# A change to a kernel

A Trainium2 kernel in raw Bass for eight cores. Each change is traced through the code before it is run; then its result is given, and at the end why.

## The inputs

From the reference program:

~~~python
kernel_name = 'mk_decoder_postln_d2_seqx_r8_7922b2'
~~~

The reference program's inputs, by name, type and shape, before any split over the cores:

~~~text
x: float32 [4, 256, 256]
itok_BxS_13_99985: int32 [4, 256]
ctx_2048: float32 [4, 256, 256]
pos_BxS2: int32 [4, 256]
itok_BxS_4096_4607: int32 [4, 256]
L0_attn_W_in: float32 [256, 1024]
L0_attn_conv_w: float32 [512, 1, 3]
L0_attn_conv_b: float32 [512]
L0_attn_W_x: float32 [512, 160]
L0_attn_W_dt: float32 [128, 512]
L0_attn_b_dt: float32 [512]
L0_attn_A_log: float32 [512, 16]
L0_attn_D: float32 [512]
L0_attn_W_out: float32 [512, 256]
L0_ffn_in_gamma: float32 [256]
L0_ffn_in_beta: float32 [256]
L0_ffn_agg_w: float32 [256, 256]
L0_ffn_agg_b: float32 [256]
L0_ffn_pn_gamma: float32 [256]
L0_ffn_pn_beta: float32 [256]
L0_ffn_d1_w: float32 [256, 1024]
L0_ffn_d1_b: float32 [1024]
L0_ffn_d2_w: float32 [1024, 256]
L0_ffn_d2_b: float32 [256]
L0_ffn_bc_w: float32 [256, 256]
L0_ffn_bc_b: float32 [256]
L0_ffn_gate_w: float32 [256, 256]
L0_ffn_gate_b: float32 [256]
L0_ffn_out_gamma: float32 [256]
L0_ffn_out_beta: float32 [256]
L1_attn_in_proj_w: float32 [10304, 256]
L1_attn_conv_w: float32 [6144, 1, 4]
L1_attn_conv_b: float32 [6144]
L1_attn_dt_bias: float32 [64]
L1_attn_A_log: float32 [64]
L1_attn_D: float32 [64]
L1_attn_norm_w: float32 [4096]
L1_attn_out_proj_w: float32 [256, 4096]
L1_xattn_Wq: float32 [2048, 256]
L1_xattn_Wk: float32 [512, 256]
L1_xattn_Wv: float32 [512, 256]
L1_xattn_Wo: float32 [256, 2048]
L1_xattn_q_norm_w: float32 [128]
L1_xattn_k_norm_w: float32 [128]
L1_ffn_router_weight: float32 [8, 256]
L1_ffn_gate_up_proj: float32 [8, 352, 256]
L1_ffn_down_proj: float32 [8, 256, 176]
L1_ffn_sh_gate_w: float32 [704, 256]
L1_ffn_sh_up_w: float32 [704, 256]
L1_ffn_sh_down_w: float32 [256, 704]
L1_ffn_shared_gate_w: float32 [1, 256]
~~~

## The kernel

This version passes the check below. Parts that the changes do not touch are left out, as marked.

~~~python
from contextlib import ExitStack
import numpy as np
import concourse.bass as bass
from concourse import mybir
F32 = mybir.dt.float32
F32R = mybir.dt.float32r
BF16 = mybir.dt.bfloat16
I32 = mybir.dt.int32
U32 = mybir.dt.uint32
ALU = mybir.AluOpType
ACT = mybir.ActivationFunctionType
AX = mybir.AxisListType
P = 128
CORES = 8
BATCH, SEQ, DM = 4, 256, 256
PAIR = CORES // BATCH
TOK = SEQ
# ... lines 18 to 23 stand in the diff
SI = SH * SP
QH, KVH, HD = 16, 4, 128
REP = QH // KVH
NE, IM, ISH = 8, 176, 704
FH = 1024
K_STEPS = 4
# ... lines 30 to 46 left out
class Link:
    def __init__(self, eng, sem):
        self.eng, self.sem, self.n = eng, sem, 0
    def mark(self, ins):
        self.n = self.n + 1
        return ins.then_inc(self.sem, 1)
    def wait(self, but=0):
        self.eng.wait_ge(self.sem, self.n - but)
    def __call__(self, ins):
        self.mark(ins)
        self.wait()
# ... lines 58 to 61 left out
def rsqrt_seed(v, link, out, half, sign=1):
    magic = 0x5F3759DF - (1 << 22) - (1 << 31 if sign < 0 else 0)
    link(v.tensor_scalar(out.bitcast(I32), half.bitcast(I32), -0.5, float(magic), ALU.mult, ALU.add))
def half_of(v, half, var, eps, scale=1.0):
    return v.tensor_scalar(half, var, 0.5 * scale, 0.5 * eps, ALU.mult, ALU.add)
def rsqrt_on_vector(v, link, out, var, tmp, eps, scale=1.0):
# ... lines 68 to 73 stand in the diff
    rsqrt_seed(v, link, out, half, sign=-1)
    for _ in range(NEWTON):
        for c in each:
            link.wait(but=n - 1)
            link.mark(v.scalar_tensor_tensor(out=part[:, c], in0=out[:, c], scalar=half[:, c], in1=out[:, c], op0=ALU.mult, op1=ALU.mult))
        for c in each:
            link.wait(but=n - 1)
            link.mark(v.scalar_tensor_tensor(out=out[:, c], in0=part[:, c], scalar=1.5, in1=out[:, c], op0=ALU.subtract, op1=ALU.mult))
    link.wait()
def rsqrt_wide(v, link, out, half, tmp):
    part, _ = tmp
# ... lines 85 to 87 left out
        link(v.scalar_tensor_tensor(out=part, in0=part, scalar=-1.0, in1=half, op0=ALU.mult, op1=ALU.mult))
        link(v.scalar_tensor_tensor(out=out, in0=part, scalar=1.5, in1=out, op0=ALU.add, op1=ALU.mult))
def rsqrt_through_psum(v, link, out, half, part):
    rsqrt_seed(v, link, out, half)
    for _ in range(NEWTON):
        link(v.scalar_tensor_tensor(out=part, in0=half, scalar=-1.0, in1=out, op0=ALU.mult, op1=ALU.mult))
        link(v.tensor_tensor(part, part, out, ALU.mult))
        link(v.scalar_tensor_tensor(out=out, in0=part, scalar=1.5, in1=out, op0=ALU.add, op1=ALU.mult))
# ... lines 96 to 107 left out
class Shared:
    def __init__(self, nc, ctx, out):
        sb = lambda name, shape, dt=F32: ctx.enter_context(nc.sbuf_tensor(name, shape, dt))
        self.nc, self.ctx, self.out = nc, ctx, out
        self.stored = self.sem("stored")
        self.all = Tokens(sb, "x", NT, parts=True)
        self.own = Tokens(sb, "own", 1, parts=False)
        self.ahead_loaded = {stage: self.sem(f"ahead_{stage}") for stage in Ahead.STAGES}
        self.half = sb("half", [P, PAIR])
# ... lines 117 to 125 left out
        self.half_ident_made = self.sem("half_ident_made")
        self.stats = sb("stats", [P, NT, 6])
# ... lines 128 to 134 stand in the diff
    def bring_in(self, act, function):
        act.activation(self.looked_at[:, self.looks:self.looks + 1], self.ones[:, 0:1], function)
        self.looks = self.looks + 1
# ... lines 138 to 140 left out
    def tmp(self, n, parts=P):
        return [self.rs_tmp[0:parts, k, 0:n] for k in range(2)]
class PostNorm:
    def __init__(self, sh, tag, x, banks, order=(0, 1)):
        self.sh, self.x, self.banks, self.order = sh, x, banks, order[0:x.n]
# ... lines 146 to 151 stand in the diff
    def add_up(self, v, link, t):
        tok, sh = self.x.tok, self.sh
# ... lines 154 to 160 stand in the diff
    def split(self, v):
        for t in range(self.x.n):
            part = (slice(None), slice(None), slice(t * P, (t + 1) * P))
# ... lines 164 to 167 left out
    def vector(self, v, add=None, one_by_one=False):
        sh, tok, n = self.sh, self.x.tok, self.x.n
        link = Link(v, self.link)
        if one_by_one:
            for t in self.order:
                self.add_up(v, link, t)
        else:
            for t in range(n):
                v.wait_ge(self.y_ready, t + 1)
                link.mark(add(t) if add else v.tensor_tensor(tok[:, t, :], tok[:, t, :], sh.psum[:, self.banks[t], 0:DM], ALU.add))
            for t in range(n):
# ... lines 179 to 188 stand in the diff
        pe.wait_ge(self.y_ready, self.x.n)
        self.sh.keep_clock(pe, spare, busy[0])
# ... lines 191 to 193 left out
    def turn(self, pe, t):
        pe.wait_ge(self.normed, self.order.index(t) + 1)
# ... lines 196 to 199 left out
    def wait_feat(self, eng):
        eng.wait_ge(self.x_feat_ready, self.x.n)
# ... lines 202 to 207 stand in the diff
        act.wait_ge(self.turned, self.order.index(t) + 1)
        act.activation(self.x.feat[:, :, t * P:(t + 1) * P],
                       self.sh.psum[:, self.banks[t], 0:DM].rearrange("p (c n) -> p c n", c=KC),
                       ACT.Copy).then_inc(self.x_feat_ready, 1)
# ... lines 212 to 223 left out
def stage_mamba(nc, sh, io):
    with ExitStack() as ctx:
        def sb(name, shape, dt=F32):
            return ctx.enter_context(nc.sbuf_tensor(name, shape, dt))
# ... lines 228 to 243 left out
        s = sh.sem
# ... lines 245 to 253 left out
            "dt_mm", "dt_positive", "abs_made", "log_done", "dt_ready", "dtu_ready"))
        b_loaded = [s(f"m_b_loaded{i}") for i in range(MS // PIECE)]
# ... lines 256 to 261 stand in the diff
        first_made, rest_made, second_made, third_made = (s("m_" + n) for n in (
            "first_made", "rest_made", "second_made", "third_made"))
        sh.kv_hi_made, ctx_hi_made, ctx_lo_made = (s("m_" + n) for n in ("kv_hi_made", "ctx_hi_made", "ctx_lo_made"))
# ... lines 265 to 267 left out
        norm = PostNorm(sh, "m", sh.all, banks=(0, 1))
        psum = sh.psum
# ... lines 270 to 323 left out
            sh.thought.load(sp, io)
        @block.gpsimd
# ... lines 326 to 331 stand in the diff
            def take_first(q):
                w, piece = piece_at(q)
# ... lines 334 to 337 left out
            def read_far_out(n):
# ... lines 339 to 342 left out
                else:
                    pool.wait_ge(summed, FAR[j - 1] + 1)
# ... lines 345 to 360 left out
        def split_late(pool):
            hi, lo = sh.attention.ctx_parts
            sh.experts.wait(pool)
# ... lines 364 to 370 left out
        sh.split_late = split_late
        @block.tensor
        def _(pe):
# ... lines 374 to 412 left out
            for n in range(MS):
# ... lines 414 to 416 left out
                for h, part in enumerate(HALVES):
# ... lines 418 to 426 left out
                    elif h == 1:
                        mm.then_inc(summed, 1)
# ... lines 429 to 438 left out
            for t in range(NT):
                for k in range(MC // 2, MC):
                    mm = output(k, t)
                mm.then_inc(norm.y_ready, 1)
# ... lines 443 to 448 left out
        def _(act):
# ... lines 450 to 452 left out
            def step(m, exists):
                if exists(0):
                    act.wait_ge(proj_done, m + 1)
                    act.activation(acc[:, m, :], psum[:, m, 0:TOK], ACT.Identity, bias=small[:, col["conv_b"]][:, m:m + 1],
                                   scale=small[:, col["conv_w"]][:, 3 * m + 1:3 * m + 2]).then_inc(acc_made, 1)
# ... lines 458 to 462 left out
            act.activation(flat_a, small[:, col["a_log"]], ACT.Exp).then_inc(a_ready, 1)
# ... lines 464 to 467 left out
            for h, part in enumerate(HALVES):
                for m in range(part.start, part.stop):
                    act.wait_ge(dt_mm, m + 1)
                    act.activation(soft[:, m, :], psum[:, m, 0:TOK], ACT.Abs,
                                   bias=small[:, col["b_dt"]][:, m:m + 1]).then_inc(abs_made, 1)
                act.wait_ge(abs_made, part.stop)
                act.activation(soft[:, part, :], soft[:, part, :], ACT.Exp, scale=-1.0).then_inc(ln_ready, 1)
            for h, part in enumerate(HALVES):
                act.wait_ge(ln_ready, h + 1)
                act.activation(soft[:, part, :], soft[:, part, :], ACT.Ln, bias=1.0).then_inc(log_done, 1)
# ... lines 478 to 485 left out
            for n in range(MS):
# ... lines 487 to 495 left out
                if n == 0:
                    sh.thought_up.wait(act)
                if n == SUMS_FROM:
                    sh.thought_down.wait(act)
# ... lines 500 to 509 left out
                act.activation(gate[:, part, :], gate[:, part, :], ACT.Silu).then_inc(gate_done, 1)
            for q in range(PARTED, 2 * PARTED):
# ... lines 512 to 517 stand in the diff
            link = Link(v, v_link)
            w = small[:, col["conv_w"]]
            v.wait_ge(small_loaded, 16)
# ... lines 521 to 527 left out
            sh.thought_small.wait(v)
# ... lines 529 to 551 left out
            flat = lambda tile, slot: tile[:, slot, :, :].rearrange("p m n -> p (m n)")
# ... lines 553 to 563 left out
            def read_out(n):
# ... lines 565 to 567 left out
                if k >= 2:
                    v.wait_ge(summed, near[k - 2] + 1)
                for tiles in [slice(0, MC)] if n < MS - 1 else HALVES:
                    shape = [P, tiles.stop - tiles.start, TOK]
                    v.tensor_tensor(read[:, k % 2, tiles, :], state[:, n % SLOTS, tiles, :],
                                    psum[:, C + k % 2, 0:TOK].unsqueeze(1).broadcast_to(shape), ALU.mult).then_inc(read_ready, 1)
# ... lines 574 to 586 left out
            v.tensor_scalar(th.d2_mean[:, :], th.d2_mean[:, :], 1.0 / DM, None, ALU.mult).then_inc(means_made, 1)
# ... lines 588 to 590 left out
        sh.came = norm
        return block
ROPE = HD // 2
KT = 2 * SEQ // P
NS = KT + REP
NTAB = KT + 1
# ... lines 597 to 602 left out
class Rope:
# ... lines 604 to 607 left out
    def scratch(self, sh, sb):
# ... lines 609 to 614 left out
        self.reduced, self.looked_up, self.minus_made, self.made, self.quarter_made, self.folded = (sh.sem("r_" + n) for n in (
            "reduced", "looked_up", "minus_made", "made", "quarter_made", "folded"))
    def angles(self, v, link):
        arg, pos_f = self.arg, self.pos_f
        shape = [P, NTAB, ROPE]
        self.group.wait(v)
# ... lines 621 to 632 left out
        link(v.scalar_tensor_tensor(out=rem[:, :, :], in0=self.cyc[:, :, :], scalar=-(PI_1, PI_2, PI_3)[part],
                                    in1=(rem if part else self.arg)[:, :, :], op0=ALU.mult, op1=ALU.add))
# ... lines 635 to 660 left out
class Ahead:
    STAGES = ("positions", "ids", "thought_small", "thought_up", "thought_down", "experts", "thought", "attention_split", "ssd_d", "ssd", "attention", "moe")
    def __init__(self, sh, stage, ctx, side=None):
        self.nc, self.ctx, self.side, self.loaded, self.loads = sh.nc, ctx, side, sh.ahead_loaded[stage], []
    def plain(self, name, shape, dt=F32):
        return self.ctx.enter_context(self.nc.sbuf_tensor(name, shape, dt, side=self.side))
    def tile(self, source, shape, spread=False, dt=F32):
# ... lines 668 to 675 left out
    def wait(self, eng):
        eng.wait_ge(self.loaded, 16 * len(self.loads))
# ... lines 678 to 707 left out
    sh.thought_small = Ahead(sh, "thought_small", ctx, side="right")
# ... lines 709 to 713 left out
    sh.ctx_feat, sh.ctx_own = w.tile("ctx_feat", [P, KC, BATCH, SEQ]), w.tile("ctx_own", [P, KC, SEQ])
# ... lines 715 to 724 left out
    late.ctx_val, late.ms = late.plain("a_ctx_val", [P, KVH, NT, HD]), late.plain("a_ms", [P, KVH, NS])
# ... lines 726 to 739 left out
    w.agg_w, w.bc_w, w.gate_w = (w.tile("f_" + n, [P, KC, DM]) for n in ("agg_w", "bc_w", "gate_w"))
# ... lines 741 to 749 left out
class Triple:
    def __init__(self, group, name, raw, k, n):
        self.n = k * n
        flat = lambda t: t[:, :, :].rearrange("p k n -> p (k n)")
        tiles = [group.plain(f"{name}_part{i}", [P, k, n], BF16) for i in range(3)]
        self.rest = flat(raw)
        self.tiles, self.parts = tiles, [flat(t) for t in tiles]
# ... lines 757 to 779 left out
def stage_token_experts(nc, sh, io):
    FC = SEQ // P
    sh.attention_late = ahead_attention(sh, sh.ctx)
    sh.half_ident = sh.ctx.enter_context(nc.sbuf_tensor("half_ident", [P, PAIR, P], F32))
    sh.ssd_ctx = ExitStack()
    sh.ssd = ahead_ssd(sh, sh.ssd_ctx)
    with ExitStack() as ctx:
        def sb(name, shape, dt=F32):
            return ctx.enter_context(nc.sbuf_tensor(name, shape, dt))
# ... lines 789 to 792 left out
        s = sh.sem
        own_ready, v_link = s("e_own_ready"), s("e_v_link")
        came = sh.came
# ... lines 796 to 798 left out
        norm = PostNorm(sh, "e", sh.all, banks=(6, 7), order=(1, 0))
        psum, ctxw = sh.psum, sh.ctx_feat
        steps = [(e, f) for e in range(NEX) for f in range(FC)]
        BANKS, BIAS = 5, th.BIAS
        block = Programs()
        @block.sync
        def _(sp):
            came.wait_feat(sp)
# ... lines 807 to 809 left out
        def _(pool):
            came.wait_feat(pool)
            sh.rope.quarter_turn(pool)
            ssd_constants(pool, sh.ssd, tri, const)
            shape = [P, PAIR, P]
            pool.tensor_tensor(sh.half_ident[:, :, :], sh.ident[:, :].unsqueeze(1).broadcast_to(shape),
                               sh.half[:, :].unsqueeze(2).broadcast_to(shape), ALU.mult).then_inc(sh.half_ident_made, 1)
# ... lines 817 to 819 left out
        def _(pe):
            sh.experts.wait(pe)
# ... lines 822 to 829 left out
            for t in norm.order:
                for j in range(NEX * FC):
                    if t == norm.order[0]:
                        pe.wait_ge(hid_done, j + 1)
                    mm = pe.matmul(psum[:, 6 + t, 0:DM], hid[:, j, t * P:(t + 1) * P], ctxw[:, j % FC, j // FC, :],
                                   start=j == 0, stop=j == NEX * FC - 1)
                mm.then_inc(norm.y_ready, 1)
            norm.turn(pe, norm.order[0])
        @block.scalar
        def _(act):
            for j in range(len(steps)):
# ... lines 841 to 847 stand in the diff
            rope = sh.rope
            wide = lambda e: mask[:, e, :].unsqueeze(1).broadcast_to([P, KC, TOK])
            came.wait_feat(v)
# ... lines 851 to 863 left out
            total = psum[:, BIAS, 3 * FH // P:3 * FH // P + 1]
            link.mark(v.scalar_tensor_tensor(out=th.d2_bias[:, :], in0=total.broadcast_to([P, KC]), scalar=-1.0 / DM,
                                             in1=th.small[:, th.col["d2_b"]], op0=ALU.mult, op1=ALU.add))
            link.mark(v.tensor_scalar(th.d2_bias_mean[:, :], total, 1.0 / DM, None, ALU.mult))
            link(v.tensor_reduce(th.d1_bias[:, :], triples(psum, BIAS, FH // P), AX.X, ALU.add))
# ... lines 869 to 875 stand in the diff
        return block
def stage_thought(nc, sh, io):
    HC = FH // P
    with sh.thought_ctx as ctx:
        def sb(name, shape, dt=F32):
            return ctx.enter_context(nc.sbuf_tensor(name, shape, dt))
        a, x, came = sh.thought, sh.all, sh.came
# ... lines 883 to 885 left out
        cen, sq, u, biased = (sb("f_" + n, [P, KC]) for n in ("cen", "sq", "u", "biased"))
        last_and_beta = sb("f_last_and_beta", [P, KC, 2])
        u_rest, u_parts = sb("f_u_rest", [P, KC]), sb("f_u_parts", [P, KC, 3], BF16)
        sq_sum, thought_sum, mean, dot = (sb("f_" + n, [P, 1]) for n in ("sq_sum", "thought_sum", "mean", "dot"))
        two_rs = sb("f_rs", [P, 2])
        rs, other_rs = two_rs[:, 0:1], two_rs[:, 1:2]
        agg_bias, down = sb("f_agg_bias", [P, KC]), sb("f_down", [P, KC])
        pre, hid, hid_rest, dots = (sb("f_" + n, [P, HC]) for n in ("pre", "hid", "hid_rest", "dots"))
        hid_parts = sb("f_hid_parts", [P, HC, 3], BF16)
        s = sh.sem
        v_link = s("f_v_link")
        u_ready, sq_ready, thought_summed, pre_ready, hid_ready, dot_ready, thought_ready = (s("f_" + n) for n in (
# ... lines 898 to 903 stand in the diff
        norm = PostNorm(sh, "f", x, banks=(0, 1))
        psum = sh.psum
        last = x.feat[:, :, SEQ - 1]
        SUM, UP, DOWN, MEAN, GATE, BC, X_BETA = 0, 1, 2, 3, 4, 5, 7
        total, step_mean = psum[:, SUM, 0:1], psum[:, MEAN, 0:1]
# ... lines 909 to 911 left out
        def _(pe):
# ... lines 913 to 928 left out
            a.wait(pe)
            pe.wait_ge(came.x_feat_ready, 1)
            sums(total, last).then_inc(summed, 1)
            pe.wait_ge(sq_ready, 1)
            sums(total, sq_sum[:, :]).then_inc(summed, 1)
# ... lines 934 to 940 left out
            sums(total, thought_sum[:, :]).then_inc(summed, 1)
            came.turn(pe, came.order[1])
            for i in range(K_STEPS):
                pe.wait_ge(sq_ready, i + 2)
                sums(total, sq_sum[:, :]).then_inc(summed, 1)
                pe.wait_ge(u_ready, i + 2)
                column_product(pe, triples(psum, UP, HC), a.d1, u_parts, HC, KC).then_inc(up_mm, 1)
                if i == 0:
                    came.wait_feat(pe)
# ... lines 950 to 957 left out
            for k in range(KC):
                mm = pe.matmul(psum[:, BC, 0:DM], thought[:, k:k + 1].broadcast_to([P, P]), a.bc_w[:, k, :],
                               start=False, stop=k == KC - 1, skip_group_check=True)
            mm.then_inc(bc_mm, 1)
            for part in range(2 * NT):
                add_beta(part)
# ... lines 964 to 977 stand in the diff
            link = Link(v, v_link)
            vec = lambda name: small[:, col[name]]
            minus_mean = lambda out, src: v.scalar_tensor_tensor(out=out, in0=total.broadcast_to([P, KC]), scalar=-1.0 / DM,
                                                                 in1=src, op0=ALU.mult, op1=ALU.add)
            def squares():
# ... lines 983 to 990 stand in the diff
            link(minus_mean(cen[:, :], last))
            squares()
            v.tensor_tensor(last_and_beta[:, :, 0], cen[:, :], vec("in_g"), ALU.mult)
# ... lines 994 to 1003 stand in the diff
                                   op0=ALU.mult, op1=ALU.add, accum_out=thought_sum[:, :]).then_inc(thought_summed, 1)
            came.normalise(v, other, other_rs)
            v.wait_ge(summed, 3)
            link.mark(v.tensor_scalar(mean[:, :], total, 1.0 / DM, None, ALU.mult))
            link(minus_mean(cen[:, :], thought[:, :]))
            for i in range(K_STEPS):
# ... lines 1010 to 1035 left out
            for t in range(NT):
                link.mark(v.tensor_tensor(mixed[:, t, :], gate[:, t, :], psum[:, BC, 0:DM], ALU.mult))
            for t in range(NT):
                link.wait(but=1)
                link.mark(v.tensor_tensor(mixed[:, t, :], mixed[:, t, :], x.tok[:, t, :], ALU.add))
            for t in range(NT):
# ... lines 1042 to 1054 stand in the diff
            norm.vector(v, add=lambda t: v.scalar_tensor_tensor(out=x.tok[:, t, :], in0=mixed[:, t, :], scalar=sh.rstd[:, t:t + 1],
                                                                in1=psum[:, X_BETA, t * DM:(t + 1) * DM], op0=ALU.mult, op1=ALU.add))
        sh.came = norm
# ... lines 1058 to 1066 left out
def read_kv(act, sh, bank, sq, first, g, val, done):
# ... lines 1068 to 1070 left out
    act.activation(val[:, g, :, :], kv_tiles(sh, bank)[:, :, HD:2 * HD], ACT.Copy).then_inc(done, 1)
class ContextKV:
    BANK = 0
    def __init__(self, sh, scratch):
        self.sh, self.sq = sh, scratch.rearrange("p (g t n) -> p g t n", g=KVH, t=NT)
        self.mm, self.read = sh.sem("a_ctx_mm"), sh.sem("a_ctx_read")
# ... lines 1077 to 1084 left out
QUAD = P // CS
# ... lines 1086 to 1097 left out
RING_IN, RING_OUT = 2, 3
# ... lines 1099 to 1120 left out
def stage_ssd(nc, sh, io):
    with sh.ssd_ctx as ctx:
        def sb(name, shape, dt=F32):
            return ctx.enter_context(nc.sbuf_tensor(name, shape, dt))
# ... lines 1125 to 1140 left out
        rs = sb("s_rs", [P, NT])
        cum_eye = sb("s_cum_eye", [P, BATCH_ROUNDS, NT, HR, CS])
        cum_dram = nc.dram_tensor("s_cum_dram", [NBATCH, NT, QUAD, CS * HB], F32, kind="Internal").ap()
        s = sh.sem
# ... lines 1145 to 1161 left out
        norm = PostNorm(sh, "h", x, banks=(4, 5))
        context = sh.context = ContextKV(sh, cum_rows[:, 0].rearrange("p t n h -> p (t n h)"))
        psum = sh.psum
        X0, Z, HT, Y0, OUT, BC = 0, 2, 3, 4, 6, 7
        bank = lambda b: psum[:, b, :].rearrange("p (a n) -> p a n", a=2)
        flat = lambda ap: ap.rearrange("p a n -> p (a n)")
# ... lines 1168 to 1189 left out
        def _(sp):
            def load_in(i, which):
                if i >= NPAIR:
                    return
                q, last = i % RING_IN, i - RING_IN
# ... lines 1195 to 1239 left out
        def _(pe):
# ... lines 1241 to 1335 left out
            def step(i, exists):
# ... lines 1337 to 1362 left out
            k.wait(pe)
# ... lines 1364 to 1372 left out
        def _(act):
            link = Link(act, a_link)
            def last_tap(dst, b, rows, done):
                for f, row in enumerate(rows):
                    w = k.conv[:, row, :]
                    act.activation(dst[:, f, :], bank(b)[:, f, :], ACT.Identity, bias=w[:, SK:SK + 1],
                                   scale=w[:, SK - 1:SK]).then_inc(done, 1)
# ... lines 1380 to 1389 left out
            def bc_silu(r):
                act.wait_ge(bc_conv, r + 1)
                act.activation(flat(bc[:, r % 2]), flat(bc[:, r % 2]), ACT.Silu).then_inc(bc_done, 1)
            def exponentials(first, count):
                act.wait_ge(seg_done, first + count)
                slots = seg[:, first % BATCH_ROUNDS:first % BATCH_ROUNDS + count].rearrange("p r a t h n -> p (r a t h n)")
                act.activation(slots, slots, ACT.Exp).then_inc(exp_done, count)
# ... lines 1397 to 1403 left out
            def step(i, exists):
# ... lines 1405 to 1408 left out
                if exists(1):
# ... lines 1410 to 1412 left out
                    act.activation(flat(hid[:, (i - 1) % 2]), psum[:, HT, :], ACT.Copy).then_inc(hid_done, 1)
# ... lines 1414 to 1417 left out
                    for f in range(2):
                        act.activation(w_out[:, q, f, :], w_out[:, q, f, :], ACT.Copy,
                                       scale=k.norm_w[:, 2 * (i - 1) + f:2 * (i - 1) + f + 1]).then_inc(w_scaled, 1)
                if exists(2):
                    act.wait_ge(yg_done, i - 1)
                    if i >= 4:
# ... lines 1424 to 1430 stand in the diff
                            exponentials(r, 1)
                    act.wait_ge(conv, i + 1)
                    act.activation(flat(acc[:, i % 2]), flat(acc[:, i % 2]), ACT.Silu).then_inc(u_done, 1)
# ... lines 1434 to 1436 left out
                    act.activation(flat(gate[:, i % 2]), psum[:, Z, :], ACT.Silu).then_inc(gate_done, 1)
# ... lines 1438 to 1445 left out
            k.wait(act)
# ... lines 1447 to 1449 left out
            act.activation(dt_f[:, :], psum[0:SH, BC, 0:TOK], ACT.Identity, bias=k.head[:, 0:1]).then_inc(dt_biased, 1)
# ... lines 1451 to 1453 left out
            act.activation(a_f[:, :], a_f[:, :], ACT.Ln, bias=1.0).then_inc(log_done, 1)
# ... lines 1455 to 1467 left out
        def _(pool):
            link = Link(pool, p_link)
            def spread_d(c):
                part = slice(c * SH // QUAD, (c + 1) * SH // QUAD)
                shape = [P, SH // QUAD, CS]
                pool.tensor_tensor(k.d_eye[:, part, :], k.d[:, part].unsqueeze(2).broadcast_to(shape),
                                   k.eye_c[:, :].unsqueeze(1).broadcast_to(shape), ALU.mult).then_inc(d_spread, 1)
# ... lines 1475 to 1500 left out
            def step(i, exists):
# ... lines 1502 to 1517 left out
            k.first.wait(pool)
# ... lines 1519 to 1534 left out
        def _(v):
            link = Link(v, v_link)
            def convolve(dst, b, rows, done):
                for back in range(1, SK):
                    for f, row in enumerate(rows):
                        if back > 1:
                            link.wait(but=1)
                        ins = v.scalar_tensor_tensor(out=dst[:, f, back:SEQ], in0=bank(b)[:, f, 0:SEQ - back],
# ... lines 1543 to 1581 left out
            def step(i, exists):
                b, q = divmod(i, SB)
                if exists(2):
# ... lines 1585 to 1589 left out
                    v.tensor_tensor(flat(yg[:, i % 2]), psum[:, Y0 + i % 2, :], flat(gate[:, i % 2]), ALU.mult).then_inc(yg_done, 1)
# ... lines 1591 to 1606 left out
            k.wait(v)
# ... lines 1608 to 1626 left out
            v.sem_inc(norm.y_ready, NT)
            norm.vector(v, add=lambda t: v.scalar_tensor_tensor(
                out=x.tok[:, t, :], in0=bank(OUT)[:, t, :], scalar=rs[:, t:t + 1], in1=x.tok[:, t, :], op0=ALU.mult, op1=ALU.add))
        sh.came = norm
        return block
def stage_attention(nc, sh, io):
    sh.moe = ahead_moe(sh, sh.ctx)
    with ExitStack() as ctx:
        def sb(name, shape, dt=F32):
            return ctx.enter_context(nc.sbuf_tensor(name, shape, dt))
# ... lines 1637 to 1639 left out
        NORMS = (0, 1), (1, 2), (2, KVH)
# ... lines 1641 to 1643 left out
        ms, rs = sh.attention_late.ms, sb("a_rs", [P, KVH, NS])
# ... lines 1645 to 1648 left out
        neg_max, bias, total, inv = (sb("a_" + n, [P, 2]) for n in ("neg_max", "bias", "total", "inv"))
# ... lines 1650 to 1652 left out
        s = sh.sem
        (own_mm, own_ready, x_mm, q_mm, kt_mm, qt_mm, s_mm, p_mm, pv_mm, wo_mm) = (s("a_" + n) for n in (
            "own_mm", "own_ready", "x_mm", "q_mm", "kt_mm", "qt_mm", "s_mm", "p_mm", "pv_mm", "wo_mm"))
        (x_read, q_read, k_hi, q_hi, exp_done, p_turned, attn_read) = (s("a_" + n) for n in (
# ... lines 1657 to 1663 stand in the diff
        norm, came = PostNorm(sh, "a", own, banks=(OUT,)), sh.came
        q_bank = lambda g: psum[:, Q + g % 2, :]
        values_of = lambda g, t: sh.attention_late.ctx_val[:, g, t, :] if t < NT else val[:, g, t - NT, :]
        FIRST, LAST = -2, QH + 2
# ... lines 1668 to 1672 left out
        def _(sp):
            came.wait_feat(sp)
            sh.moe.load(sp, io)
        @block.gpsimd
        def _(pool):
            def add_keys(g):
                pool.wait_ge(ctx_parts_done, g + 1)
                pool.wait_ge(k_parts, g + 1)
                pool.tensor_tensor(k_rot[:, g], k_rot[:, g], k_t2[:, g], ALU.add).then_inc(k_sum, 1)
            def add_queries(g):
                pool.wait_ge(q_parts, g + 1)
                pool.tensor_tensor(q_rot[:, g], q_rot[:, g], q_t2[:, g % 2], ALU.add).then_inc(q_rot_done, 1)
            def norm_keys(g, b):
                pool.wait_ge(k_sum, g + 1)
                pool.wait_ge(factors_done, b + 1)
                flat = k_rot[:, g].rearrange("p t a n -> p t (a n)")
                pool.tensor_tensor(flat, flat, rs[:, g, 0:KT].unsqueeze(2).broadcast_to([P, KT, HD]), ALU.mult).then_inc(k_rot_done, 1)
# ... lines 1690 to 1700 left out
        def _(pe):
# ... lines 1702 to 1711 left out
            def turn_queries(g):
                pe.wait_ge(q_rot_done, g + 1)
# ... lines 1714 to 1720 left out
            def turn_keys(g):
                pe.wait_ge(k_rot_done, g + 1)
# ... lines 1723 to 1753 left out
            def output(n):
# ... lines 1755 to 1758 left out
                mm.then_inc(wo_mm if n < QH - 1 else norm.y_ready, 1)
            def turn_own():
                pe.wait_ge(came.normed, NT)
# ... lines 1762 to 1769 left out
            sh.attention_late.wait(pe)
            came.wait_feat(pe)
            came.wait_parts(pe)
# ... lines 1773 to 1794 left out
        def _(act):
            def read_x(g):
                act.wait_ge(x_mm, g + 1)
                if g >= 1:
                    act.wait_ge(x_read, g)
                read_kv(act, sh, X + g % 2, sq, NT, g, val, x_read)
            def read_q(g):
                act.wait_ge(q_mm, g + 1)
                if g >= 1:
                    act.wait_ge(q_read, g)
                for h in range(REP):
# ... lines 1806 to 1811 stand in the diff
            def first_part_q(g):
                act.wait_ge(qt_mm, g + 1)
                act.activation(q_f[0][:, g, :, :].rearrange("p h n -> p (h n)"), psum[:, Q_TURN, :], ACT.Copy).then_inc(q_hi, 1)
            def exps(n, g, h):
# ... lines 1816 to 1818 left out
                act.activation(prob[:, n % 2, :], psum[:, SCORE + n % 2, :], ACT.Exp, bias=bias[:, n % 2:n % 2 + 1],
                               scale=q_scale[:, g, h:h + 1], accum_out=total[:, n % 2:n % 2 + 1]).then_inc(exp_done, 1)
# ... lines 1821 to 1825 left out
            def scale_probs(n):
                act.wait_ge(inv_done, n + 1)
                act.activation(prob[:, n % 2, :], prob[:, n % 2, :], ACT.Copy, scale=inv[:, n % 2:n % 2 + 1]).then_inc(scaled, 1)
# ... lines 1829 to 1836 left out
            for g in range(KVH):
                if g == KVH - 1:
                    first_part_q(0)
# ... lines 1840 to 1845 stand in the diff
                if 0 <= n - 1 < QH:
                    attended(n - 1)
                if 0 <= n < QH:
                    probs_turned(n)
                if 0 <= n + 1 < QH:
                    scale_probs(n + 1)
# ... lines 1852 to 1858 stand in the diff
            def take_own():
                link(v.tensor_scalar(own.tok[:, 0, :], x.tok[:, 0, :], sh.half[:, 0:1], None, ALU.mult))
                link(v.scalar_tensor_tensor(out=own.tok[:, 0, :], in0=x.tok[:, 1, :], scalar=sh.half[:, 1:2],
                                            in1=own.tok[:, 0, :], op0=ALU.mult, op1=ALU.add))
            def rotate(rot, t2, src, cos, sin, done):
                src = src.rearrange("p t (a n) -> p t a n", a=2)
                link.mark(v.tensor_tensor(rot, src, cos, ALU.mult))
# ... lines 1866 to 1872 left out
            def rotate_x(g):
                v.wait_ge(x_read, g + 1)
                rotate_keys(g, X + g % 2, slice(NT, KT), k_parts)
            def rotate_q(g):
                v.wait_ge(q_read, g + 1)
                if g >= 2:
                    v.wait_ge(q_rot_done, g - 1)
# ... lines 1880 to 1882 left out
            def factors(b):
                first, end = NORMS[b]
# ... lines 1885 to 1895 stand in the diff
                rsqrt_wide(v, link, flat(rs), flat(ms), sh.tmp((end - first) * NS))
                v.tensor_scalar(q_scale[:, g, :], rs[:, g, KT:NS], HD ** -0.5, None, ALU.mult).then_inc(factors_done, 1)
# ... lines 1898 to 1904 left out
            def maxima(n, g, h):
# ... lines 1906 to 1912 left out
                v.tensor_tensor(bias[:, p], neg_max[:, p], q_scale[:, g, h:h + 1], ALU.mult).then_inc(bias_done, 1)
            def invert_total(n):
# ... lines 1915 to 1918 left out
                v.reciprocal(inv[:, p], total[:, p]).then_inc(inv_done, 1)
# ... lines 1920 to 1945 left out
        sh.came = norm
        return block
NSH = ISH // IM
NV = NE + NSH
IC = 2
IP = IM // IC
def stage_moe(nc, sh, io):
    with ExitStack() as ctx:
        def sb(name, shape, dt=F32):
            return ctx.enter_context(nc.sbuf_tensor(name, shape, dt))
# ... lines 1956 to 1958 left out
        neg_max, total = sb("x_neg_max", [P, 1]), sb("x_total", [P, 1])
# ... lines 1960 to 1965 left out
        s = sh.sem
# ... lines 1967 to 1973 left out
        GU, TURN, OUT, ROUTE = 0, RING, RING + 2, RING + 3
        norm, came = PostNorm(sh, "x", x, banks=(OUT,)), sh.came
        psum = sh.psum
        block = Programs()
        @block.sync
        def _(sp):
            sp.wait_ge(norm.normed, 1)
# ... lines 1981 to 1983 left out
        def _(pool):
            came.wait_feat(pool)
# ... lines 1986 to 1989 left out
        def _(pe):
            sh.moe.wait(pe)
            came.wait_feat(pe)
# ... lines 1993 to 1995 left out
            def step(e, exists):
# ... lines 1997 to 2021 left out
        def _(act):
            act.wait_ge(shifted_done, 1)
            act.activation(shifted[:, :], shifted[:, :], ACT.Exp).then_inc(r_act, 1)
            act.wait_ge(turned_over, 1)
            act.activation(share[:, NE:NV], minus_gate[:, 0:1].broadcast_to([P, NSH]), ACT.Exp).then_inc(r_act, 1)
            sh.bring_in(act, ACT.Silu)
            def step(e, exists):
# ... lines 2029 to 2033 left out
                if exists(1):
                    act.wait_ge(ht_mm, e)
                    if exists(3):
# ... lines 2037 to 2043 stand in the diff
            v.wait_ge(r_mm, 1)
            v.tensor_copy(logit[:, :], psum[:, ROUTE, 0:NE + 1]).then_inc(logit_ready, 1)
# ... lines 2046 to 2065 left out
            v.reciprocal(share[:, NE:NV], share[:, NE:NV]).then_inc(shared_done, 1)
# ... lines 2067 to 2074 left out
            v.wait_ge(dn_mm, NV)
            v.sem_inc(norm.y_ready, 1)
# ... lines 2077 to 2080 left out
    before = nc.snapshot_sems()
    sh.came = None
# ... lines 2083 to 2108 left out
        sh = Shared(nc, ctx, out)
# ... lines 2110 to 2113 left out
def lay_out(i):
# ... lines 2115 to 2133 left out
    tiles = lambda a, n: a.T.reshape(KC, P, -1, n).transpose(2, 1, 0, 3)
# ... lines 2135 to 2158 left out
def lay_out_core(i, core):
    b, half = divmod(core, PAIR)
# ... lines 2161 to 2182 left out
~~~

## The check

Each version is built for the chip and then run in the instruction-level simulator with its race detector on. The run must end, and the outputs must be finite and agree with the reference within bounds. A version can fail by a data race, a semaphore race, a deadlock, NaN or inf, wrong values, a read of memory that it has not written, or a refusal by the build. The simulator fills memory that was never written with NaN and refuses most reads of bytes that still belong to an earlier tile. The race detector takes semaphore waits and drains, with what follows from them, as order. Queue order serves between TensorE's matmuls and transposes, except in the row-tile case below; on another engine it does not order a compute instruction's write after an earlier compute instruction's read, whatever the distance. It also counts as data races, when nothing orders them, two engines on one PSUM bank and 32-partition quadrant, reads included; two matmuls from different row tiles of one tiling mode into one bank and quadrant; and two Pool instructions in which different Q7 cores both read or both write the same 16 partitions, the cores being counted from each operand's start partition. A wait on an engine's compute instruction covers its earlier compute instructions. Most reads of SBUF or PSUM bytes last written under another tensor's name are refused, padding included.

## Change 1, to the kernel above

~~~diff
--- before.py
+++ after.py
@@ -18,6 +18,7 @@
 NT = TOK // P
 KC = DM // P
 LN_EPS = 1e-5
+FF_EPS = 1e-6
 MI, MS, MR = 512, 16, 128
 MC = MI // P
 SH, SP, SG, SK, CS = 64, 64, 8, 4, 32
@@ -68,6 +69,19 @@
     half, part = tmp
     link(half_of(v, half, var, eps, scale))
     rsqrt_of_half(v, link, out, half, part)
+ROOT = ACT.Abs_reciprocal_sqrt
+def minus_half_of(v, out, var, eps, scale=1.0):
+    return v.tensor_scalar(out, var, -0.5 * scale, -0.5 * eps, ALU.mult, ALU.add)
+def refine(v, link, root, minus_half, part):
+    n = root.shape[-1]
+    each = [slice(j, j + 1) for j in range(n)]
+    link.wait()
+    for c in each:
+        link.mark(v.scalar_tensor_tensor(out=part[:, c], in0=root[:, c], scalar=minus_half[:, c], in1=root[:, c], op0=ALU.mult, op1=ALU.mult))
+    for c in each:
+        link.wait(but=n - 1)
+        link.mark(v.scalar_tensor_tensor(out=root[:, c], in0=part[:, c], scalar=1.5, in1=root[:, c], op0=ALU.add, op1=ALU.mult))
+    link.wait()
 def rsqrt_of_half(v, link, out, half, part):
     n = out.shape[-1]
     each = [slice(j, j + 1) for j in range(n)]
@@ -128,7 +142,8 @@
         self.mean_var = sb("mean_var", [P, NT, 2])
         self.rstd = sb("rstd", [P, NT])
         self.rs_tmp = sb("rs_tmp", [P, 2, 16])
-        self.looked_at, self.looks = sb("looked_at", [P, 16]), 0
+        self.looked_at, self.looks = sb("looked_at", [P, 48]), 0
+        self.eps = sb("eps", [P, 2])
         self.psum = ctx.enter_context(nc.psum_tensor("psum", [P, 8, 512], F32))
     def sem(self, name):
         return self.nc.alloc_semaphore(name=name)
@@ -146,6 +161,7 @@
         self.y_ready = sh.sem(f"{tag}_y_ready")
         self.link = sh.sem(f"{tag}_norm_link")
         self.normed = sh.sem(f"{tag}_normed")
+        self.var_ready, self.rooted = sh.sem(f"{tag}_var_ready"), sh.sem(f"{tag}_rooted")
         self.turned = sh.sem(f"{tag}_turned")
         self.x_feat_ready = sh.sem(f"{tag}_x_feat")
         self.hi_ready, self.lo_ready = sh.sem(f"{tag}_x_hi"), sh.sem(f"{tag}_x_lo")
@@ -154,7 +170,12 @@
         v.wait_ge(self.y_ready, self.order.index(t) + 1)
         link(v.tensor_tensor(tok[:, t, :], tok[:, t, :], sh.psum[:, self.banks[t], 0:DM], ALU.add))
         link(v.bn_stats(sh.stats[:, t, :], tok[:, t, :]))
-        link(v.bn_aggr(sh.mean_var[:, t, :], sh.stats[:, t, :]))
+        v.bn_aggr(sh.mean_var[:, t, :], sh.stats[:, t, :]).then_inc(self.var_ready, 1)
+    def prepare(self, act):
+        self.sh.bring_in(act, ROOT)
+    def root(self, act, tiles, ready):
+        act.wait_ge(self.var_ready, ready)
+        act.activation(self.sh.rstd[:, tiles], self.sh.mean_var[:, tiles, 1], ROOT, bias=self.sh.eps[:, 0:1]).then_inc(self.rooted, 1)
     def normalise(self, v, t, rstd):
         tok = self.x.tok
         v.tensor_scalar(tok[:, t, :], tok[:, t, :], self.sh.mean_var[:, t, 0:1], rstd, ALU.subtract, ALU.mult).then_inc(self.normed, 1)
@@ -179,10 +200,13 @@
                 link.wait(but=n - 1)
                 link.mark(v.bn_stats(sh.stats[:, t, :], tok[:, t, :]))
             for t in range(n):
-                link.wait(but=n - 1)
-                link.mark(v.bn_aggr(sh.mean_var[:, t, :], sh.stats[:, t, :]))
-            link.wait()
-        rsqrt_on_vector(v, link, sh.rstd[:, 0:n], sh.mean_var[:, 0:n, 1], sh.tmp(n), LN_EPS)
+                link.wait(but=n - 1 - t)
+                v.bn_aggr(sh.mean_var[:, t, :], sh.stats[:, t, :]).then_inc(self.var_ready, 1)
+        v.wait_ge(self.var_ready, n)
+        minus_half, part = sh.tmp(n)
+        link.mark(minus_half_of(v, minus_half, sh.mean_var[:, 0:n, 1], LN_EPS))
+        v.wait_ge(self.rooted, 1)
+        refine(v, link, sh.rstd[:, 0:n], minus_half, part)
         for t in range(n):
             self.normalise(v, t, sh.rstd[:, t:t + 1])
     def tensor(self, pe, busy=(0, 0), spare=None):
@@ -202,6 +226,7 @@
     def wait_parts(self, eng):
         eng.wait_ge(self.lo_ready, self.x.n)
     def scalar(self, act):
+        self.root(act, slice(0, self.x.n), self.x.n)
         for t in range(self.x.n):
             self.take(act, t)
     def take(self, act, t):
@@ -256,6 +281,7 @@
         decay_ready, drive_ready, scan_done, read_ready, summed = (s("m_" + n) for n in (
             "decay_ready", "drive_ready", "scan_done", "read_ready", "summed"))
         y_gated, v_link = s("m_y_gated"), s("m_v_link")
+        eps_made = s("m_eps_made")
         resets_made, z_kept, c_mm = s("m_resets_made"), s("m_z_kept"), s("m_c_mm")
         c_far_loaded, far_ready = s("m_c_far_loaded"), s("m_far_ready")
         near = [n for n in range(MS) if n not in FAR]
@@ -326,6 +352,8 @@
         def _(pool):
             pool.memset(sh.ones[:, :], 1.0).then_inc(const_made, 1)
             pool.memset(sh.ident[:, :], 0.0).then_inc(const_made, 1)
+            pool.memset(sh.eps[:, 0:1], LN_EPS).then_inc(eps_made, 1)
+            pool.memset(sh.eps[:, 1:2], FF_EPS).then_inc(eps_made, 1)
             pool.wait_ge(const_made, 2)
             pool.affine_select(out=sh.ident[:, :], in_=sh.ident[:, :], compare_op=ALU.not_equal, fill=1.0,
                                base=0, pattern=[[-1, P]], channel_multiplier=1).then_inc(const_made, 1)
@@ -512,6 +540,8 @@
                 make_second(q)
             sh.attention.wait(act)
             act.activation(kv_hi, w_kv, ACT.Copy).then_inc(sh.kv_hi_made, 1)
+            norm.prepare(act)
+            act.wait_ge(eps_made, 2)
             norm.scalar(act)
         @block.vector
         def _(v):
@@ -841,7 +871,10 @@
                 act.wait_ge(pre_done, j + 1)
                 act.activation(hid[:, j, :], psum[:, j % BANKS, 0:TOK], ACT.Silu).then_inc(silu_done, 1)
             sh.rope.look_up(act)
-            norm.take(act, norm.order[0])
+            norm.prepare(act)
+            last = norm.order[0]
+            norm.root(act, slice(last, last + 1), 1)
+            norm.take(act, last)
         @block.vector
         def _(v):
             link, n_link = Link(v, v_link), Link(v, norm.link)
@@ -869,7 +902,11 @@
             link(v.tensor_tensor(th.d1_bias[:, :], th.d1_bias[:, :], th.small[:, th.col["d1_b"]], ALU.add))
             last = norm.order[0]
             norm.add_up(v, n_link, last)
-            rsqrt_on_vector(v, n_link, sh.rstd[:, last:last + 1], sh.mean_var[:, last, 1:2], sh.tmp(1), LN_EPS)
+            v.wait_ge(norm.var_ready, 1)
+            minus_half, part = sh.tmp(1)
+            n_link.mark(minus_half_of(v, minus_half, sh.mean_var[:, last, 1:2], LN_EPS))
+            v.wait_ge(norm.rooted, 1)
+            refine(v, n_link, sh.rstd[:, last:last + 1], minus_half, part)
             norm.normalise(v, last, sh.rstd[:, last:last + 1])
             norm.add_up(v, n_link, norm.order[1])
         sh.came = norm
@@ -898,6 +935,7 @@
             "u_ready", "sq_ready", "thought_summed", "pre_ready", "hid_ready", "dot_ready", "thought_ready"))
         summed, means_mm, up_mm, down_mm, gate_mm, bc_mm = (s("f_" + n) for n in (
             "summed", "means_mm", "up_mm", "down_mm", "gate_mm", "bc_mm"))
+        rooted, out_var, out_rooted = (s("f_" + n) for n in ("step_rooted", "out_var", "out_rooted"))
         gelu_done, gate_ready, beta_added, kv_lo_made = (s("f_" + n) for n in ("gelu_done", "gate_ready", "beta_added", "kv_lo_made"))
         w_kv, kv_hi, kv_lo = (w[:, :, :, :].rearrange("p c g n -> p (c g n)") for w in [sh.attention.kv] + sh.attention.kv_parts)
         cut = KC * KVH * 2 * HD // K_STEPS
@@ -964,14 +1002,26 @@
             norm.tensor(pe)
         @block.scalar
         def _(act):
-            sh.bring_in(act, ACT.Gelu)
-            came.take(act, came.order[1])
+            other = came.order[1]
+            act.wait_ge(came.var_ready, 2)
+            act.activation(other_rs, sh.mean_var[:, other, 1:2], ROOT, bias=sh.eps[:, 0:1]).then_inc(rooted, 1)
+            act.wait_ge(summed, 2)
+            act.activation(rs, total, ROOT, bias=sh.eps[:, 1:2], scale=1.0 / DM).then_inc(rooted, 1)
+            came.take(act, other)
             for i in range(K_STEPS):
+                act.wait_ge(summed, i + 4)
+                act.activation(rs, total, ROOT, bias=sh.eps[:, 1:2], scale=1.0 / DM).then_inc(rooted, 1)
+                sh.bring_in(act, ACT.Gelu)
                 act.wait_ge(pre_ready, i + 1)
                 act.activation(hid[:, :], pre[:, :], ACT.Gelu).then_inc(gelu_done, 1)
                 act.activation(hid_parts[:, :, 0], pre[:, :], ACT.Gelu).then_inc(gelu_done, 1)
+                if i < K_STEPS - 1:
+                    sh.bring_in(act, ROOT)
             act.wait_ge(gate_mm, NT)
             act.activation(gate[:, :, :].rearrange("p t n -> p (t n)"), psum[:, GATE, :], ACT.Sigmoid).then_inc(gate_ready, 1)
+            norm.prepare(act)
+            act.wait_ge(out_var, NT)
+            act.activation(sh.rstd[:, :], sh.mean_var[:, :, 1], ROOT, bias=sh.eps[:, 1:2]).then_inc(out_rooted, 1)
             norm.scalar(act)
         @block.vector
         def _(v):
@@ -983,8 +1033,11 @@
                 v.scalar_tensor_tensor(out=sq[:, :], in0=cen[:, :], scalar=1.0, in1=cen[:, :], op0=ALU.mult, op1=ALU.mult,
                                        accum_out=sq_sum[:, :]).then_inc(sq_ready, 1)
             def norm_factor(n):
+                minus_half, part = sh.tmp(1)
                 v.wait_ge(summed, n)
-                rsqrt_on_vector(v, link, rs, total, sh.tmp(1), 1e-6, scale=1.0 / DM)
+                link.mark(minus_half_of(v, minus_half, total, FF_EPS, 1.0 / DM))
+                v.wait_ge(rooted, n - 1)
+                refine(v, link, rs, minus_half, part)
             v.wait_ge(sh.rope.made, 8)
             v.wait_ge(sh.kv_hi_made, 1)
             v.wait_ge(summed, 1)
@@ -994,10 +1047,12 @@
             v.tensor_copy(last_and_beta[:, :, 1], vec("in_b")).then_inc(u_ready, 1)
             half, part = sh.tmp(2)
             other = came.order[1]
-            link.mark(half_of(v, half[:, 1:2], sh.mean_var[:, other, 1:2], LN_EPS))
+            v.wait_ge(came.var_ready, 2)
+            link.mark(minus_half_of(v, half[:, 1:2], sh.mean_var[:, other, 1:2], LN_EPS))
             v.wait_ge(summed, 2)
-            link(half_of(v, half[:, 0:1], total, 1e-6, 1.0 / DM))
-            rsqrt_of_half(v, link, two_rs[:, :], half, part)
+            link.mark(minus_half_of(v, half[:, 0:1], total, FF_EPS, 1.0 / DM))
+            v.wait_ge(rooted, 2)
+            refine(v, link, two_rs[:, :], half, part)
             v.wait_ge(up_mm, 1)
             link(v.tensor_tensor(agg_bias[:, :], agg[:, :, 1], vec("agg_b"), ALU.add))
             v.scalar_tensor_tensor(out=thought[:, :], in0=agg[:, :, 0], scalar=rs, in1=agg_bias[:, :],
@@ -1042,13 +1097,16 @@
                 link.wait(but=1)
                 link.mark(v.bn_stats(sh.stats[:, t, :], mixed[:, t, :]))
             for t in range(NT):
-                link.wait(but=1)
-                link.mark(v.bn_aggr(sh.mean_var[:, t, :], sh.stats[:, t, :]))
+                link.wait(but=NT - 1 - t)
+                v.bn_aggr(sh.mean_var[:, t, :], sh.stats[:, t, :]).then_inc(out_var, 1)
             for t in range(NT):
-                link.wait(but=1)
+                v.wait_ge(out_var, t + 1)
                 link.mark(v.scalar_tensor_tensor(out=mixed[:, t, :], in0=mixed[:, t, :], scalar=sh.mean_var[:, t, 0:1],
                                                  in1=a.out_g[:, :], op0=ALU.subtract, op1=ALU.mult))
-            rsqrt_on_vector(v, link, sh.rstd[:, :], sh.mean_var[:, :, 1], sh.tmp(NT), 1e-6)
+            minus_half, part = sh.tmp(NT)
+            link.mark(minus_half_of(v, minus_half, sh.mean_var[:, :, 1], FF_EPS))
+            v.wait_ge(out_rooted, 1)
+            refine(v, link, sh.rstd[:, :], minus_half, part)
             v.wait_ge(beta_added, NT)
             v.wait_ge(kv_lo_made, K_STEPS)
             v.sem_inc(norm.y_ready, NT)
@@ -1424,7 +1482,7 @@
                         act.wait_ge(sq_added, i - 2)
                     act.activation(flat(sq[:, i % 2]), flat(yg[:, i % 2]), ACT.Square).then_inc(sq_done, 1)
                 if i == NPAIR:
-                    sh.bring_in(act, ACT.Exp)
+                    norm.prepare(act)
                 if exists(0):
                     if i == 0:
                         for r in range(BATCH_ROUNDS):
@@ -1657,7 +1715,7 @@
             "x_read", "q_read", "k_hi", "q_hi", "exp_done", "p_turned", "attn_read"))
         (ctx_parts_done, k_parts, q_parts, factors_done, k_split, q_split, bias_done, scaled, v_link) = (s("a_" + n) for n in (
             "ctx_parts_done", "k_parts", "q_parts", "factors_done", "k_split", "q_split", "bias_done", "scaled", "v_link"))
-        k_sum, k_rot_done, q_rot_done, inv_done = (s("a_" + n) for n in ("k_sum", "k_rot_done", "q_rot_done", "inv_done"))
+        k_sum, k_rot_done, q_rot_done, inv_done, rooted = (s("a_" + n) for n in ("k_sum", "k_rot_done", "q_rot_done", "inv_done", "kq_rooted"))
         psum = sh.psum
         CTX, X, Q, OWN = ContextKV.BANK, 4, 6, 7
         SCORE, K_TURN, Q_TURN, TURN, OUT, PV = 0, 2, 3, 4, 5, 6
@@ -1806,6 +1864,10 @@
                     ins = act.activation(sq[:, NT + h, :], q_bank(g)[:, h * P:(h + 1) * P], ACT.Square,
                                          accum_out=ms[:, g, KT + h:KT + h + 1])
                 ins.then_inc(q_read, 1)
+            def root(g):
+                act.wait_ge(x_read, g + 1)
+                act.wait_ge(q_read, g + 1)
+                act.activation(rs[:, g, :], ms[:, g, :], ROOT, bias=sh.eps[:, 1:2], scale=1.0 / HD).then_inc(rooted, 1)
             def first_part_k(g):
                 act.wait_ge(kt_mm, g + 1)
                 act.activation(k_f[0][:, g, :], psum[:, K_TURN, :], ACT.Copy).then_inc(k_hi, 1)
@@ -1840,6 +1902,11 @@
                     first_part_k(0)
                 read_x(g)
                 read_q(g)
+                if g < 2:
+                    root(g)
+                if g == 1:
+                    sh.bring_in(act, ACT.Exp)
+            norm_prepared = LAST - 3
             for n in range(FIRST, LAST):
                 if 0 <= n + 1 < QH:
                     exps(n + 1, (n + 1) // REP, (n + 1) % REP)
@@ -1852,7 +1919,10 @@
                 for g in later(n, 4):
                     first_part_k(g)
                     first_part_q(g)
+                if n == norm_prepared:
+                    norm.prepare(act)
             norm.scalar(act)
+            sh.bring_in(act, ACT.Exp)
         @block.vector
         def _(v):
             link = Link(v, v_link)
@@ -1885,11 +1955,13 @@
                 g = slice(first, end)
                 flat = lambda t: t[:, g, :].rearrange("p g n -> p (g n)")
                 if end <= 2:
-                    half, part = (psum[:, SCORE + 1, k * NS:(k + 1) * NS] for k in range(2))
-                    link.wait()
+                    minus_half, part = (psum[:, SCORE + 1, k * NS:(k + 1) * NS] for k in range(2))
                     v.wait_ge(ctx_parts_done, KVH)
-                    link(v.tensor_scalar(half, flat(ms), 0.5 / HD, 0.5e-6, ALU.mult, ALU.add))
-                    rsqrt_through_psum(v, link, flat(rs), half, part)
+                    link(minus_half_of(v, minus_half, flat(ms), FF_EPS, 1.0 / HD))
+                    v.wait_ge(rooted, end)
+                    link(v.tensor_tensor(part, minus_half, flat(rs), ALU.mult))
+                    link(v.tensor_tensor(part, part, flat(rs), ALU.mult))
+                    link(v.scalar_tensor_tensor(out=flat(rs), in0=part, scalar=1.5, in1=flat(rs), op0=ALU.add, op1=ALU.mult))
                     v.tensor_scalar(q_scale[:, first, :], rs[:, first, KT:NS], HD ** -0.5, None, ALU.mult).then_inc(factors_done, 1)
                     return
                 link(v.tensor_scalar(flat(ms), flat(ms), 0.5 / HD, 0.5e-6, ALU.mult, ALU.add))
@@ -2037,7 +2109,10 @@
                         act.wait_ge(dn_mm, e - 2)
                     act.activation(hid_f[:, (e - 1) % 2, :, :].rearrange("p c n -> p (c n)"), psum[0:IP, TURN + (e - 1) % 2, 0:IC * P],
                                    ACT.Copy).then_inc(ht_read, 1)
+                if e == NV - 1:
+                    norm.prepare(act)
             pipeline(NV, step, 1)
+            norm.root(act, slice(0, 1), 1)
         @block.vector
         def _(v):
             link = Link(v, v_link)
~~~

### Trace

1. The diff, hunk by hunk.
- Constants: `FF_EPS = 1e-6`.
- Helpers: `ROOT = ACT.Abs_reciprocal_sqrt`, `minus_half_of`, `refine` (one Newton step, column by column).
- `Shared`: `looked_at` grows from 16 to 48 columns; new `eps` [P, 2].
- `PostNorm`: semaphores `var_ready` and `rooted`; `add_up`, `prepare`, `root`, `vector` and `scalar` rewritten so that ScalarE makes `rstd`.
- Mamba: Pool memsets of `eps`, `eps_made`, and the Act wait.
- Experts: `root` for tile 1, with Vector refining it.
- Thought: ScalarE roots for `other_rs`, `rs` and the output norm; `rooted`, `out_var`, `out_rooted`.
- SSD: `bring_in` function swapped for ROOT.
- Attention: `root(g)` for g < 2; `factors` for end <= 2.
- MoE: `prepare` and `root`.

2. `refine` arithmetic. With h = -0.5(var+eps), `part = r*h*r`, then `(part + 1.5)*r` = r(1.5 - 0.5(var+eps)r²). The sign is right. For n = 2, the marks are p0, p1, r0, r1. Before r0 `wait(but=1)` covers p0; before r1 it covers p1. For n = 1, `but=0` covers p0. The opening `link.wait()` covers the `minus_half` mark. One step from a table seed is quadratic, so a small seed error remains small.

3. `vector`, n = 2. Marks are add0, add1, stats0, stats1. The old aggr loop used `but=n-1` with aggr marks counted. Now aggr increments `var_ready`, so n does not advance: t=0 uses `but=1`, covering stats0; t=1 uses `but=0`, covering stats1. For n = 1, `but=0`. Then `wait_ge(var_ready, n)` precedes the reader `minus_half_of`. With `one_by_one`, `add_up` increments `var_ready` once per tile, giving 2. These counts close.

4. Is `rstd` protected from an earlier reader when ScalarE writes it? In mamba this is its first write. `norm.scalar` waits `var_ready >= 2`, and `rooted >= 1` gates Vector's refine. ScalarE's `take` waits on `turned`, which depends on `normed`, hence on Vector, which waits on `rooted`, issued earlier in the Act queue. No cycle. `eps_made >= 2` precedes the mamba read of `eps`; later Act reads follow that wait on the same engine. The two memsets write disjoint columns but are two Pool instructions, both writing all partitions; each core writes its own 16, so there is no cross-core conflict. Both increments come from Pool and the wait is for the full total.

5. Experts. The order is (1, 0). `add_up(1)` increments `var_ready` to 1; Act's `root(slice(1, 2), 1)` writes `rstd[:,1]`. The last of the earlier readers of `rstd[:,1]` is mamba's Vector `normalise`; Act's mamba `take` waited on `turned`, after `normed`, so they are ordered. Vector waits `rooted >= 1`, refines, normalises. Then `add_up(0)` raises `var_ready` to 2. The `link` wait inside it covers stats. The `mean_var` read of tile 0 is later guarded by `var_ready >= 2` on both engines.
`add_up` for the second tile rewrites `stats[:, 0]` and `mean_var[:, 0]`, whose older readers were in mamba on Vector and Act. Act's mamba root read of `mean_var[:, 0:2, 1]` finished before Vector's `rooted` wait. Vector's readers there, `normalise`, complete through `normed`; a same-engine write after read is needed now. `came.wait_feat(v)` at the experts start needs feature turns after `normed`, so that closes.

6. Thought: `rooted` (`f_step_rooted`) values. Act issues other_rs → 1, rs → 2, then steps i = 0..3 → 3..6. Vector waits 2 for the first refine. `norm_factor(n)` waits `rooted >= n - 1`. `summed` counts: total 1, sq 2, thought 3, then steps 4..7. So step i has n = i + 4 if its left-out call passes that, and n - 1 = i + 3, matching. Act waits `summed, i + 4`, consistent with the PE order.

7. Does Act overwrite `rs` while Vector still reads it? Step i's Act write waits for `summed >= i+4`, which follows PE waiting `sq_ready >= i+2`. `squares` for step 0 reads `cen`, made by `link(minus_mean(...))` from `thought`, which was written with `rs` as scalar; PE's `sums(total, thought_sum)` waits on that instruction. So the reader of `rs` completed before `summed` = 3. For i = 1 the readers of `rs` in step 0 precede the new thought and its `sq_ready` increment, which a wait covers along with earlier Vector instructions. Ordered.

8. PSUM bank SUM. Act and Vector now both read `total` in bank 0, on all four quadrants. Act: `act.activation(rs, total, ROOT, ...)` waits `summed >= 2`. Vector: `v.wait_ge(summed, 2)` then `minus_half_of(v, half[:, 0:1], total, FF_EPS, 1.0 / DM)`. Is anything between them? Vector's `wait_ge(rooted, 2)` comes only after its own read; Act waits for no Vector semaphore after that read. Both are released by the same `summed` value and read the same bank. The Trainium skill's page on PSUM says two engines on one bank and quadrant at once collide, reads against reads included. The check counts two engines on one bank and quadrant as a race unless ordered.

9. Could another wait order that pair? Act before its read waits `came.var_ready >= 2`, an experts increment, and `summed >= 2`. Vector before its read waits `var_ready` and `summed >= 2`, not `rooted`. The `rooted` increment of the Act root is met by Vector only at `v.wait_ge(rooted, 2)`, after the read was issued. The pair is unordered in both directions.
The same form recurs in `norm_factor`: `v.wait_ge(summed, n)`, the read of `total`, then `v.wait_ge(rooted, n - 1)`; Act reads on `summed >= i + 4`. Four more pairs.

10. Does layout save it? `total = psum[:, SUM, 0:1]` is one view for both engines, bank 0, partitions 0–127. There is no quadrant separation. Nor can an unseen line stand between the first pair: both sides are printed consecutively in the diff.

11. Remaining places. Attention `root(g)` reads `ms[:, g, :]`, with `x_read` and `q_read` from Act itself; the context part of `ms` has left-out writers. `factors` waits `rooted >= end`, 1 then 2, matching g < 2; the removed `link.wait()` precedes a scratch write to SCORE + 1, guarded by `ctx_parts_done`. `LAST - 3` = 15, so `prepare` falls after the final exponential at n = 14. MoE's `root` needs `var_ready` 1, reached in `vector` with n = 1. The `looked_at` growth is 128 bytes per partition, and `eps` is 8. Nothing here comes before the thought collision.

12. Forecast: the earliest fault shown is the unordered pair of reads of PSUM bank 0 in the thought stage, ScalarE against VectorE, both released by `summed` = 2. The lack of order holds on every schedule, so the detector should report a data race through a bank conflict. The less certain points are the left-out builder treatment of `Abs_reciprocal_sqrt` and the left-out `ms` writers.

Verdict before the run: it fails with a data race (chance of passing: 10 in 100).

### Result

The version failed with a data race.

~~~text
PsumBankConflict: PSUM bank conflict (core 0): Activation READ(psum) and the earlier DVE READ(psum) both use PSUM bank 0, partitions 0-31, and nothing orders them: the earlier instruction is DVE instruction #121 and engine Activation is only synchronized with DVE instructions through #117.
Prior Instruction I-1492 : DVE TensorScalarPtr wait:S[f_summed]>=2 out=[dt.float32@rs_tmp_set:[[32, 128], [1, 1]]] in=[dt.float32@psum_set:[[4096, 128], [1, 1]], -0.001953125, -0.0000005] op0=AluOpType.mult reverse0=False op1=AluOpType.add reverse1=False apply_transpose=False is_tensor_scalar_addr=False is_scalar_tensor_tensor=False is_tensor_tensor_scan=False negate_second_output=False  update:S[f_v_link]++1
Current Instruction I-1165 : ACT Activation wait:S[f_summed]>=2 out=[dt.float32@f_rs_set:[[2, 128], [1, 1]]] in=[dt.float32@psum_set:[[4096, 128], [1, 1]], dt.float32@eps_set+1:[[2, 128], [1, 1]], 0.00390625, 0] func=ActivationFunctionType.Abs_reciprocal_sqrt  update:S[f_step_rooted]++1
~~~

## Trying a fix

Steps 8 and 9 found this fault: DVE #121 (I-1492) and Activation I-1165 read PSUM bank 0 after `f_summed` >= 2; Activation knows DVE only through #117. Vector's read must follow `rooted`. `norm_factor` has the same slip on `total`, so its wait moves too.

~~~diff
--- before.py
+++ after.py
@@ -1036,6 +1036,6 @@
                 minus_half, part = sh.tmp(1)
                 v.wait_ge(summed, n)
+                v.wait_ge(rooted, n - 1)
                 link.mark(minus_half_of(v, minus_half, total, FF_EPS, 1.0 / DM))
-                v.wait_ge(rooted, n - 1)
                 refine(v, link, rs, minus_half, part)
             v.wait_ge(sh.rope.made, 8)
@@ -1051,6 +1051,6 @@
             link.mark(minus_half_of(v, half[:, 1:2], sh.mean_var[:, other, 1:2], LN_EPS))
             v.wait_ge(summed, 2)
+            v.wait_ge(rooted, 2)
             link.mark(minus_half_of(v, half[:, 0:1], total, FF_EPS, 1.0 / DM))
-            v.wait_ge(rooted, 2)
             refine(v, link, two_rs[:, :], half, part)
             v.wait_ge(up_mm, 1)
~~~

Each Vector read of `total` now follows the ScalarE root's `rooted` increment. Earlier Vector reads reach ScalarE through `sq_ready` and `summed`. Counts stay 2, then likely 3 to 6 in the steps. ScalarE needs no later Vector work before those roots, so no cycle appears, and `refine` still opens with `link.wait()`. The remaining risk lies in left-out step lines and in later stages that the first run never reached, such as attention's `ms` and `rs`. Chance of passing: 77 in 100.

The patched version passed the check.

The run confirms that the moved waits cure the fault; nothing was run on a chip. VectorE's scaling of `total` gives up its overlap with ScalarE's root. "Vector's read must follow `rooted`" is too strong: ScalarE waiting for VectorE's read would also serve. "Each Vector read of `total`" leaves out the `minus_mean` after `summed` 1, which precedes every root of `total`. The "likely 3 to 6" guessed at left-out calls, and no run tested the `norm_factor` hunk alone.

## Why change 1 failed

The deciding rule, two engines on one bank and quadrant, reads included, stands in the check and in the Trainium skill's PSUM page. Before the change only VectorE read `total` for these roots, in `half_of`, so no second reader needed ordering.

A chip would be exposed too: the PSUM page measured a ScalarE read with a VectorE read on one bank and quadrant raising `PSUM_COLLISION`, with mostly wrong data when they overlap. Whether these one-column reads would overlap on a chip was not run.

The trace in hindsight. Steps 8 and 9 decided it, and the message confirms the first pair. Step 10's point that the layout gives no separation holds as well.

Step 9 goes past the printed lines with "Four more pairs". The body of `norm_factor` shows the form, but the calls with their n are left out. The printed `summed` and `rooted` counts fit n = i + 4, which step 6 gave as a condition, and the message reports only the first pair.

Step 12's doubt about the builder and `Abs_reciprocal_sqrt` is settled: the failing version was built and ran, and the patched version passes with it. Its other doubt, the left-out `ms` writers, brought no failure in the patched version.

To carry over. When a change gives ScalarE an access to a PSUM bank and quadrant that VectorE also reads or writes, check that waits, direct or through other engines, put one access after the other; a shared wait on the matmul's semaphore releases both at once.
